# Source rows for the fourth tile: periodic split between TensorE picking and GpSimd gathering over six buffers

A Trainium2 kernel in raw Bass, reviewed for correctness before it was run.

## The reference

~~~python
import numpy as np
import jax
import jax.numpy as jnp
def _softmax(x, axis=-1):
    return jax.nn.softmax(x, axis=axis)
def _gelu(x):
    return jax.nn.gelu(x, approximate=True)
def _silu(x):
    return jax.nn.silu(x)
def _sigmoid(x):
    return jax.nn.sigmoid(x)
def _layernorm(x, axis=-1, eps=1e-05):
    m = jnp.mean(x, axis=axis, keepdims=True)
    v = jnp.var(x, axis=axis, keepdims=True)
    return (x - m) / jnp.sqrt(v + eps)
def _scatter_add(tgt, idx, src, axis=0):
    return tgt.at[idx].add(src)
def _segment_sum(src, seg, n):
    return jax.ops.segment_sum(src, seg, n)
kernel_name = 'mk_gnn_preln_d1_gnn_r32_d316df'
def setup_inputs(seed: int=0):
    np.random.seed(seed)
    _w = jnp.asarray
    def _rec_inputs():
        import jax
        import jax.numpy as jnp
        _gk = jax.random.key(seed)
        x = -0.0009044 + 1 * jax.random.normal(jax.random.fold_in(_gk, 1), (3125, 16), jnp.float32)
        src = jax.random.randint(jax.random.fold_in(_gk, 2), (100000,), 0, 3125, jnp.int32)
        dst = jnp.minimum((3125 * jax.random.uniform(jax.random.fold_in(_gk, 3), (100000,)) ** 2.0).astype(jnp.int32), 99999)
        _o = jnp.argsort(dst, stable=True)
        src = src[_o]
        dst = dst[_o]
        edge_attr_8 = 0.000398945 + 1.00003 * jax.random.normal(jax.random.fold_in(_gk, 11), (100000, 8), jnp.float32)
        return (x, src, dst, edge_attr_8)
    x, src, dst, edge_attr_8 = _rec_inputs()
    def _L0_gnn_setup():
        import jax, jax.numpy as jnp
        import numpy as np
        N_NODES = 3125
        N_EDGES = 25000
        IN_C = 16
        OUT_C = 16
        EDGE_DIM = 8
        HIDDEN = 64
        def _layernorm(h, w, b, eps=1e-05):
            mu = jnp.mean(h, axis=-1, keepdims=True)
            var = jnp.mean(jnp.square(h - mu), axis=-1, keepdims=True)
            return (h - mu) * jax.lax.rsqrt(var + eps) * w + b
        key = jax.random.key(seed)
        ks = jax.random.split(key, 12)
        x = jax.random.normal(ks[0], (N_NODES, IN_C), dtype=jnp.float32)
        edge_index = jax.random.randint(ks[1], (2, N_EDGES), 0, N_NODES, dtype=jnp.int64)
        edge_attr = jax.random.normal(ks[2], (N_EDGES, EDGE_DIM), dtype=jnp.float32)
        s1 = 1.0 / np.sqrt(EDGE_DIM)
        s2 = 1.0 / np.sqrt(HIDDEN)
        s3 = 1.0 / np.sqrt(IN_C)
        W1 = jax.random.uniform(ks[3], (EDGE_DIM, HIDDEN), jnp.float32, -s1, s1)
        b1 = jax.random.uniform(ks[4], (HIDDEN,), jnp.float32, -s1, s1)
        W2 = jax.random.uniform(ks[5], (HIDDEN, OUT_C * IN_C), jnp.float32, -s2, s2)
        b2 = jax.random.uniform(ks[6], (OUT_C * IN_C,), jnp.float32, -s2, s2)
        root = jax.random.uniform(ks[7], (IN_C, OUT_C), jnp.float32, -s3, s3)
        bias = jnp.zeros((OUT_C,), jnp.float32)
        ln_w = jnp.ones((OUT_C,), jnp.float32)
        ln_b = jnp.zeros((OUT_C,), jnp.float32)
        return {'x': x, 'edge_index': edge_index, 'edge_attr': edge_attr, 'W1': W1, 'b1': b1, 'W2': W2, 'b2': b2, 'root': root, 'bias': bias, 'ln_w': ln_w, 'ln_b': ln_b}
    _L0_gnn_all = _L0_gnn_setup()
    _L0_gnn_in = {k: v for k, v in _L0_gnn_all.items() if k in ('W1', 'b1', 'W2', 'b2', 'root', 'bias', 'ln_w', 'ln_b')}
    del _L0_gnn_all
    return {'x': x, 'src': src, 'dst': dst, 'edge_attr_8': edge_attr_8, 'L0_gnn_W1': _L0_gnn_in['W1'], 'L0_gnn_b1': _L0_gnn_in['b1'], 'L0_gnn_W2': _L0_gnn_in['W2'], 'L0_gnn_b2': _L0_gnn_in['b2'], 'L0_gnn_root': _L0_gnn_in['root'], 'L0_gnn_bias': _L0_gnn_in['bias'], 'L0_gnn_ln_w': _L0_gnn_in['ln_w'], 'L0_gnn_ln_b': _L0_gnn_in['ln_b']}
def reference(x, src, dst, edge_attr_8, L0_gnn_W1, L0_gnn_b1, L0_gnn_W2, L0_gnn_b2, L0_gnn_root, L0_gnn_bias, L0_gnn_ln_w, L0_gnn_ln_b):
    import jax
    import jax.numpy as jnp
    def _L0_gnn_ref(x, edge_index, edge_attr, W1, b1, W2, b2, root, bias, ln_w, ln_b):
        import jax, jax.numpy as jnp
        import numpy as np
        N_NODES = 3125
        N_EDGES = 25000
        IN_C = 16
        OUT_C = 16
        EDGE_DIM = 8
        HIDDEN = 64
        def _layernorm(h, w, b, eps=1e-05):
            mu = jnp.mean(h, axis=-1, keepdims=True)
            var = jnp.mean(jnp.square(h - mu), axis=-1, keepdims=True)
            return (h - mu) * jax.lax.rsqrt(var + eps) * w + b
        src = edge_index[0]
        dst = edge_index[1]
        h = jax.nn.silu(edge_attr @ W1 + b1)
        We = (h @ W2 + b2).reshape(-1, IN_C, OUT_C)
        msg = jnp.einsum('ei,eio->eo', x[src], We)
        summed = jax.ops.segment_sum(msg, dst, num_segments=N_NODES)
        cnt = jax.ops.segment_sum(jnp.ones_like(dst, dtype=x.dtype), dst, num_segments=N_NODES)
        aggr = summed / jnp.maximum(cnt, 1.0)[:, None]
        out = aggr + x @ root + bias
        out = _layernorm(out, ln_w, ln_b)
        return jax.nn.silu(out + x)
    edge_index = jnp.stack([src, dst])
    h = jnp.maximum(_layernorm(x, axis=-1), 0.0)
    x = x + _L0_gnn_ref(h, edge_index, edge_attr_8, L0_gnn_W1, L0_gnn_b1, L0_gnn_W2, L0_gnn_b2, L0_gnn_root, L0_gnn_bias, L0_gnn_ln_w, L0_gnn_ln_b)
    return x
_drawn_inputs = setup_inputs
def setup_inputs(seed=0):
    import zlib
    import numpy as np
    out = dict(_drawn_inputs(seed))
    spreads = {'L0_gnn_bias': (0.0, 0.1), 'L0_gnn_ln_w': (1.0, 0.2), 'L0_gnn_ln_b': (0.0, 0.1)}
    factors = {}
    for name, (base, spread) in spreads.items():
        noise = np.random.default_rng([zlib.crc32(name.encode()), seed]).standard_normal(out[name].shape)
        drawn = base * np.exp(spread * noise) if base else spread * noise
        out[name] = jnp.asarray(drawn.astype(out[name].dtype))
    for name, factor in factors.items():
        out[name] = (out[name] * factor).astype(out[name].dtype)
    return out
~~~

## The kernel before

This version passed the check below.

~~~python
import concourse.bass as bass
from concourse import mybir
from contextlib import ExitStack
P = 128
N_NODES = 3125
N_EDGES = 100000
C = 16
ED = 8
HID = 64
HALVES = P // HID
TILES = 4
GE = TILES * P
HE = GE // HALVES
NG = -(-N_EDGES // GE)
WINS = -(-N_NODES // P)
PAD_DST = WINS * P
POOL_TILES = TILES - 1
PE_TILE = TILES - 1
PAIR = 2
MC = 2 * C + 1
BANK = 512
WB = BANK // MC
BUFS = 6
PBUFS = BUFS // PAIR
LOW = 256
CHUNKS = LOW // P
HIGHS = -(-N_NODES // LOW)
SCALE = 2.0 ** 13
FLOOR = -8.0
EPS = 1e-5
def gnn_layer(nc, x, edge_t, edge_src, edge_dst, pick_src, dst_rows, w1, b1, w2, b2, root, rows, rows_one,
              x_table, span_table, out):
    fp32, i32, fp16, u8 = mybir.dt.float32, mybir.dt.int32, mybir.dt.float16, mybir.dt.uint8
    ALU, ACT, AX = mybir.AluOpType, mybir.ActivationFunctionType, mybir.AxisListType
    ROWS2 = NG // 2
    FULL = N_NODES // P
    REST = N_NODES - FULL * P
    KC = P // C
    CH = -(-WINS // KC)
    ROW_ONES = HALVES * ED
    with ExitStack() as ctx:
        def sb(name, shape, dt=fp32):
            return ctx.enter_context(nc.sbuf_tensor(name, shape, dt))
        def ps(name, shape):
            return ctx.enter_context(nc.psum_tensor(name, shape, fp32))
        def sem(name):
            return ctx.enter_context(nc.semaphore(name))
        x_in = sb("x_in", [P, WINS, C])
        xh = sb("xh", [P, WINS, C])
        xh_b = sb("xh_b", [P, WINS, C])
        sq = sb("sq", [P, WINS, C])
        cen = sb("cen", [P, WINS, C])
        root_part = sb("root_part", [P, WINS, C])
        stat = sb("stat", [P, 3, WINS])
        one = sb("one", [P, 1])
        eps = sb("eps", [P, 1])
        warm = sb("warm", [P, 1])
        row_params = sb("row_params", [P, 3, C])
        ident = sb("ident", [P, P])
        root_diag = sb("root_diag", [P, P])
        b2_diag = sb("b2_diag", [P, P])
        xT = sb("xT", [P, CH, P])
        node_i = sb("node_i", [P, WINS * P], i32)
        node_f = sb("node_f", [P, WINS * P])
        dst_sb = sb("dst_sb", [ROWS2, 2, GE], i32)
        span_f = sb("span_f", [ROWS2, 2, 2], i32)
        span_w = sb("span_w", [ROWS2, 2, 2], i32)
        spans = sb("spans", [1, NG * 2], i32)
        w1_diag = sb("w1_diag", [P, P])
        w2_diag = sb("w2_diag", [P, HALVES * C * C])
        xh_scaled = sb("xh_scaled", [P, WINS, C])
        pick_hi = sb("pick_hi", [P, CHUNKS, C, HIGHS], fp16)
        pick_lo = sb("pick_lo", [P, CHUNKS, C, HIGHS], fp16)
        lower_f = sb("lower_f", [HIGHS, C, HIGHS])
        lower = sb("lower", [HIGHS, C, HIGHS], fp16)
        byte_no = sb("byte_no", [P, CHUNKS], i32)
        ea = [sb(f"ea{i}", [P, HE]) for i in range(BUFS)]
        src_ix = [sb(f"src_ix{i}", [P, POOL_TILES], i32) for i in range(BUFS)]
        dst_ix = [sb(f"dst_ix{i}", [P, TILES], i32) for i in range(BUFS)]
        mx = [sb(f"mx{i}", [P, TILES, MC]) for i in range(BUFS)]
        pick_ix = [sb(f"pick_ix{i}", [P, PAIR * P], i32) for i in range(PBUFS)]
        low_hot = [sb(f"low_hot{i}", [P, CHUNKS, PAIR * P], fp16) for i in range(PBUFS)]
        high_hot = [sb(f"high_hot{i}", [HIGHS, PAIR * P], fp16) for i in range(PBUFS)]
        hT = [sb(f"hT{i}", [P, HE]) for i in range(2)]
        prod = [sb(f"prod{i}", [P, TILES, C, C]) for i in range(2)]
        apart = [sb(f"apart{i}", [P, TILES, P]) for i in range(3)]
        onehot = [sb(f"onehot{i}", [P, TILES, P]) for i in range(2)]
        onehot_x = sb("onehot_x", [P, TILES, P])
        acc = ps("acc", [P, 2 * BANK])
        hps = ps("hps", [P, BANK])
        picked = ps("picked", [P, BANK])
        we = [ps(f"we{i}", [P, TILES, C * C]) for i in range(2)]
        pT = we[0][:, 0:2, :].rearrange("p t c -> p (t c)")
        s_x = sem("s_x")
        s_par = sem("s_par")
        s_w = sem("s_w")
        s_dst = sem("s_dst")
        s_one = sem("s_one")
        s_fill = sem("s_fill")
        s_ones = sem("s_ones")
        s_warm = sem("s_warm")
        s_eaz = sem("s_eaz")
        s_eaf = sem("s_eaf")
        s_iota = sem("s_iota")
        s_id0 = sem("s_id0")
        s_id = sem("s_id")
        s_low = sem("s_low")
        s_byte = sem("s_byte")
        s_dz = sem("s_dz")
        s_diag = sem("s_diag")
        s_b2 = sem("s_b2")
        s_v = sem("s_v")
        s_var = sem("s_var")
        s_sd = sem("s_sd")
        s_xh = sem("s_xh")
        s_table = sem("s_table")
        s_tables = sem("s_tables")
        s_nodes = sem("s_nodes")
        s_xT = sem("s_xT")
        s_xTc = sem("s_xTc")
        s_root = sem("s_root")
        s_rootc = sem("s_rootc")
        s_spanw = sem("s_spanw")
        s_spand = sem("s_spand")
        s_span = sem("s_span")
        s_ea = [sem(f"s_ea{i}") for i in range(BUFS)]
        s_src = [sem(f"s_src{i}") for i in range(BUFS)]
        s_dst_ix = [sem(f"s_dst_ix{i}") for i in range(BUFS)]
        s_gath = [sem(f"s_gath{i}") for i in range(BUFS)]
        s_pix = [sem(f"s_pix{i}") for i in range(PBUFS)]
        s_hots = sem("s_hots")
        s_pick = sem("s_pick")
        s_sel = sem("s_sel")
        s_hps = sem("s_hps")
        s_h = sem("s_h")
        s_we = sem("s_we")
        s_prod = sem("s_prod")
        s_msg = sem("s_msg")
        s_ap = sem("s_ap")
        s_oh = sem("s_oh")
        s_first = sem("s_first")
        s_ohx = sem("s_ohx")
        s_scatx = sem("s_scatx")
        s_all = sem("s_all")
        s_xs = sem("s_xs")
        s_pre = sem("s_pre")
        s_act = sem("s_act")
        s_fin = sem("s_fin")
        s_out = sem("s_out")
        block = ctx.enter_context(nc.Block())
        ROUNDS = NG // BUFS
        def loop_groups(eng, step):
            for n in range(BUFS):
                step(n, n, n, 1)
            with eng.Fori(1, ROUNDS) as it:
                for b in range(BUFS):
                    step(it * BUFS + b, b, None, it + 1)
            for n in range(ROUNDS * BUFS, NG):
                step(n, n % BUFS, None, n // BUFS + 1)
        @block.sync
        def _(sp):
            sp.dma_start(x_in[:, :, :], x.rearrange("(w p) c -> p w c", p=P)).then_inc(s_x, 16)
            def load(n, b, early, k):
                if early is None:
                    sp.wait_ge(s_hps, n - BUFS + 1)
                sp.dma_start(ea[b][0:ROW_ONES, :], edge_t[bass.ds(n, 1), :, :].rearrange("a f e -> (a f) e")).then_inc(s_ea[b], 16)
                if early is None:
                    sp.wait_ge(s_gath[b], 16 * POOL_TILES * (k - 1))
                sp.dma_start(src_ix[b][:, :], edge_src[bass.ds(n, 1), :, :].rearrange("a p t -> (a p) t")).then_inc(s_src[b], 16)
                if early is None:
                    sp.wait_ge(s_h, n - BUFS + 3)
                sp.dma_start(dst_ix[b][:, :], edge_dst[bass.ds(n, 1), :, :].rearrange("a p t -> (a p) t")).then_inc(s_dst_ix[b], 16)
                if b % PAIR == 0:
                    q = b // PAIR
                    if early is None:
                        sp.wait_ge(s_pick, n - BUFS + 1)
                    sp.dma_start(pick_ix[q][:, :], pick_src[bass.ds(n, PAIR), :].rearrange("(a g) e -> a (g e)", a=1)
                                 .to_broadcast([P, PAIR * P])).then_inc(s_pix[q], 16)
            sp.wait_ge(s_eaz, BUFS)
            for n in range(BUFS):
                if n == 2:
                    sp.wait_ge(s_xh, 1)
                    sp.dma_start(x_table.rearrange("(w p) c -> p w c", p=P), xh[:, :, :]).then_inc(s_table, 16)
                load(n, n, n, 1)
            sp.wait_ge(s_spanw, 1)
            sp.dma_start(span_table.rearrange("(r k) -> r k", k=4), span_w[:, :, :].rearrange("r a b -> r (a b)")).then_inc(s_spand, 16)
            sp.wait_ge(s_spand, 16)
            sp.dma_start(spans[:, :], span_table.rearrange("(a k) -> a k", a=1)).then_inc(s_span, 16)
            with sp.Fori(1, ROUNDS) as it:
                for b in range(BUFS):
                    load(it * BUFS + b, b, None, it + 1)
            for n in range(ROUNDS * BUFS, NG):
                load(n, n % BUFS, None, n // BUFS + 1)
            sp.wait_ge(s_table, 16)
            sp.wait_ge(s_fin, 1)
            sp.dma_start(out[0:FULL * P, :].rearrange("(w p) c -> p w c", p=P), cen[:, 0:FULL, :]).then_inc(s_out, 16)
            sp.dma_start(out[FULL * P:N_NODES, :], cen[0:REST, FULL, :]).then_inc(s_out, 16)
            sp.wait_ge(s_out, 32)
        @block.gpsimd
        def _(pool):
            for b in range(BUFS):
                nc.gpsimd.memset(ea[b][:, :], 0.0).then_inc(s_eaz, 1)
            nc.gpsimd.memset(root_diag[:, :], 0.0).then_inc(s_dz, 1)
            nc.gpsimd.memset(b2_diag[:, :], 0.0).then_inc(s_dz, 1)
            nc.gpsimd.memset(ident[:, :], 0.0).then_inc(s_id0, 1)
            nc.gpsimd.memset(lower_f[:, :, :], FLOOR).then_inc(s_id0, 1)
            nc.gpsimd.iota(byte_no[:, :], pattern=[[P, CHUNKS]], base=0, channel_multiplier=1).then_inc(s_byte, 1)
            pool.wait_ge(s_id0, 2)
            nc.gpsimd.affine_select(out=ident[:, :], in_=ident[:, :], compare_op=ALU.not_equal, fill=1.0,
                                    base=0, pattern=[[-1, P]], channel_multiplier=1).then_inc(s_id, 1)
            nc.gpsimd.affine_select(out=lower_f[:, :, :], in_=lower_f[:, :, :], compare_op=ALU.not_equal, fill=0.0,
                                    base=0, pattern=[[0, C], [-1, HIGHS]], channel_multiplier=1).then_inc(s_low, 1)
            nc.gpsimd.iota(node_i[:, :], pattern=[[1, WINS * P]], base=0, channel_multiplier=0).then_inc(s_iota, 1)
            added = pool.alloc_register("groups_added")
            pool.reg_mov(added, 3)
            pool.wait_ge(s_table, 16)
            def gather(n, b, early, k):
                if early is None and not isinstance(n, int):
                    so_far = pool.snap(added, min_val=1, max_val=NG)
                    filled = pool.snap(16 * k)
                    pool.wait_ge(s_src[b], filled)
                    pool.wait_ge(s_pick, so_far)
                    pool.reg_add(added, added, 1)
                else:
                    pool.wait_ge(s_src[b], 16 * k)
                    if early is None:
                        pool.wait_ge(s_pick, n - BUFS + 3)
                for t in range(POOL_TILES):
                    pool.indirect_dma_start(
                        out=mx[b][:, t, C + 1:MC], out_offset=None, in_=x_table,
                        in_offset=bass.IndirectOffsetOnAxis(ap=src_ix[b][:, t:t + 1], axis=0)).then_inc(s_gath[b], 16)
            loop_groups(pool, gather)
        @block.scalar
        def _(act):
            act.wait_ge(s_one, 2)
            nc.scalar.activation(warm[:, 0:1], one[:, :], ACT.Sqrt).then_inc(s_warm, 1)
            act.dma_start(dst_sb[:, :, :], dst_rows.rearrange("(r h) e -> r h e", h=2)).then_inc(s_dst, 16)
            act.dma_start(row_params[:, :, :], rows).then_inc(s_par, 16)
            act.wait_ge(s_fill, 2)
            for h in range(HALVES):
                act.dma_start(w1_diag[h * ED:(h + 1) * ED, h * HID:(h + 1) * HID], w1).then_inc(s_w, 16)
                act.dma_start(w1_diag[ROW_ONES:ROW_ONES + 1, h * HID:(h + 1) * HID], b1).then_inc(s_w, 16)
                act.dma_start(w2_diag[h * HID:(h + 1) * HID, h * C * C:(h + 1) * C * C], w2).then_inc(s_w, 16)
            act.wait_ge(s_eaz, BUFS)
            for b in range(BUFS):
                act.dma_start(ea[b][ROW_ONES:ROW_ONES + 1, :], rows_one).then_inc(s_eaf, 16)
            act.wait_ge(s_var, 1)
            nc.scalar.activation(stat[:, 1, :], stat[:, 0, :], ACT.Sqrt, scale=1.0 / C, bias=eps[:, :]).then_inc(s_sd, 1)
            act.wait_ge(s_dz, 2)
            for k in range(KC):
                act.dma_start(root_diag[k * C:(k + 1) * C, k * C:(k + 1) * C], root).then_inc(s_diag, 16)
            for k in range(KC):
                act.dma_start(b2_diag[k * C:(k + 1) * C, k * C:(k + 1) * C], b2).then_inc(s_b2, 16)
            act.wait_ge(s_span, 16)
            act.wait_ge(s_nodes, 1)
            made = act.alloc_register("windows_made")
            act.reg_mov(made, 1)
            windows = act.alloc_register("windows_begun")
            act.reg_mov(windows, 1)
            def one_hots(hot, away, b, w):
                for t in range(TILES):
                    nc.scalar.activation(away[:, t, :], node_f[:, bass.ds(w * P, P)], ACT.Abs,
                                         bias=dst_ix[b][:, t:t + 1], scale=-1.0).then_inc(s_ap, 1)
                act.wait_ge(s_ap, act.snap(windows, min_val=1, max_val=NG * WINS) * TILES)
                act.reg_add(windows, windows, 1)
                return nc.scalar.activation(hot[:, :, :], away[:, :, :], ACT.Relu, bias=one[:, :], scale=-1.0)
            def further(n, b, lo):
                hi = act.value_load(spans[0:1, bass.ds(2 * n + 1, 1)], min_val=0, max_val=WINS - 1)
                with act.If(hi - lo):
                    with act.Fori(lo + 1, hi + 1) as w:
                        act.wait_ge(s_scatx, act.snap(made, min_val=1, max_val=NG * WINS))
                        one_hots(onehot_x, apart[2], b, w).then_inc(s_ohx, 1)
                        act.reg_add(made, made, 1)
            def hidden(n, b, early):
                act.wait_ge(s_hps, n + 1)
                if early is None or early >= 2:
                    act.wait_ge(s_we, n - 1)
                nc.scalar.activation(hT[b % 2][:, :], hps[:, 0:HE], ACT.Silu).then_inc(s_h, 1)
            def step(n, b, early, k):
                if not (isinstance(n, int) and n == NG - 1):
                    hidden(n + 1, (b + 1) % BUFS, early + 1 if early is not None and early < BUFS - 1 else None)
                lo = act.value_load(spans[0:1, bass.ds(2 * n, 1)], min_val=0, max_val=WINS - 1)
                act.wait_ge(s_dst_ix[b], 16 * k)
                if early is None or early >= 2:
                    act.wait_ge(s_first, n - 1)
                one_hots(onehot[b % 2], apart[b % 2], b, lo).then_inc(s_oh, 1)
                further(n, b, lo)
            hidden(0, 0, 0)
            loop_groups(act, step)
            act.wait_ge(s_warm, 1)
            nc.scalar.activation(warm[:, 0:1], one[:, :], ACT.Sqrt).then_inc(s_warm, 1)
            act.wait_ge(s_var, 2)
            nc.scalar.activation(stat[:, 1, :], stat[:, 0, :], ACT.Sqrt, scale=1.0 / C, bias=eps[:, :]).then_inc(s_sd, 1)
            act.wait_ge(s_warm, 2)
            nc.scalar.activation(warm[:, 0:1], one[:, :], ACT.Silu).then_inc(s_warm, 1)
            act.wait_ge(s_pre, 1)
            nc.scalar.activation(sq[:, :, :], cen[:, :, :], ACT.Silu).then_inc(s_act, 1)
        @block.tensor
        def _(pe):
            def node_product(table, diag, nth):
                flat = table[:, :, :].rearrange("p w c -> p (w c)")
                for k in range(CH):
                    cols = min(P, WINS * C - k * P)
                    nc.tensor.transpose(pT[0:cols, k * P:(k + 1) * P], flat[:, k * P:k * P + cols],
                                        ident[:, :]).then_inc(s_xT, 1)
                pe.wait_ge(s_xTc, nth)
                for k in range(CH):
                    cols = min(P, WINS * C - k * P)
                    nc.tensor.matmul(pT[:, k * P:k * P + cols], xT[0:cols, k, :], diag[0:cols, 0:cols],
                                     start=True, stop=True).then_inc(s_root, 1)
            pe.wait_ge(s_xh, 1)
            pe.wait_ge(s_id, 1)
            pe.wait_ge(s_diag, 16 * KC)
            node_product(xh, root_diag, 1)
            pe.sem_inc(s_scatx, 1)
            def hidden(n, b, early, k):
                pe.wait_ge(s_ea[b], 16 * k)
                if early is None or early >= 1:
                    pe.wait_ge(s_h, n)
                nc.tensor.matmul(hps[:, 0:HE], w1_diag[:, :], ea[b][:, :], start=True, stop=True).then_inc(s_hps, 1)
            def edge_matrices(n, b, early):
                pe.wait_ge(s_h, n + 1)
                if early is None or early >= 2:
                    pe.wait_ge(s_prod, n - 1)
                for j in range(TILES // HALVES):
                    last = nc.tensor.matmul(we[b % 2][:, HALVES * j:HALVES * (j + 1), :], hT[b % 2][:, j * P:(j + 1) * P],
                                            w2_diag[:, :], start=True, stop=True)
                last.then_inc(s_we, 1)
            def pick(n, b, early):
                q, at = b // PAIR, (b % PAIR) * P
                if b % PAIR == 0:
                    pe.wait_ge(s_hots, n // PAIR + 1 if isinstance(n, int) else (n - b) // PAIR + (b // PAIR + 1))
                if early is None or early >= 1:
                    pe.wait_ge(s_sel, n)
                to = picked[:, 0:C * HIGHS]
                for c in range(CHUNKS):
                    for part in (pick_hi, pick_lo):
                        nc.tensor.matmul(to, low_hot[q][:, c, at:at + P], part[:, c, :, :],
                                         start=(c == 0 and part is pick_hi), stop=False)
                nc.tensor.matmul(to, high_hot[q][:, at:at + P], lower[:, :, :], start=False, stop=True).then_inc(s_pick, 1)
            def add_window(hot, b, w):
                at = w * MC + ((w + (BANK // 32 - WB)) // (BANK // 32)) * (BANK - WB * MC)
                for t in range(TILES):
                    last = nc.tensor.matmul(acc[:, bass.ds(at, MC)], hot[:, t, :], mx[b][:, t, :],
                                            start=False, stop=False, skip_group_check=True)
                return last
            def scatter(n, b):
                lo = pe.value_load(spans[0:1, bass.ds(2 * n, 1)], min_val=0, max_val=WINS - 1)
                hi = pe.value_load(spans[0:1, bass.ds(2 * n + 1, 1)], min_val=0, max_val=WINS - 1)
                pe.wait_ge(s_msg, n + 1)
                pe.wait_ge(s_oh, n + 1)
                add_window(onehot[b % 2], b, lo).then_inc(s_first, 1)
                with pe.If(hi - lo):
                    with pe.Fori(lo + 1, hi + 1) as w:
                        pe.reg_add(done, done, 1)
                        pe.wait_ge(s_ohx, pe.snap(done, min_val=1, max_val=NG * WINS))
                        add_window(onehot_x, b, w).then_inc(s_scatx, 1)
            pe.wait_ge(s_w, 16 * 3 * HALVES)
            pe.wait_ge(s_eaf, 16 * BUFS)
            pe.wait_ge(s_ones, 1 + BUFS)
            pe.wait_ge(s_tables, 3)
            pe.wait_ge(s_span, 16)
            pe.wait_ge(s_rootc, 1)
            done = pe.alloc_register("windows_done")
            pe.reg_mov(done, 0)
            hidden(0, 0, 0, 1)
            pick(0, 0, 0)
            edge_matrices(0, 0, 0)
            hidden(1, 1, 1, 1)
            pick(1, 1, 1)
            def step(n, b, early, k):
                left = NG - 1 - n if isinstance(n, int) else NG
                def ahead(m):
                    at = (b + m) % BUFS
                    new = early + m if early is not None and early + m < BUFS else None
                    return n + m, at, new
                if left >= 1:
                    edge_matrices(*ahead(1))
                if left >= 2:
                    hidden(*ahead(2), k + 1 if b + 2 >= BUFS else k)
                scatter(n, b)
                if left >= 2:
                    pick(*ahead(2))
            loop_groups(pe, step)
            pe.drain().then_inc(s_all, 1)
            pe.wait_ge(s_xs, 1)
            pe.wait_ge(s_b2, 16 * KC)
            node_product(sq, b2_diag, 2)
        @block.vector
        def _(dve):
            chain = [0]
            def link(ins):
                chain[0] += 1
                ins.then_inc(s_v, 1)
                dve.wait_ge(s_v, chain[0])
            def wide(ap, k=C):
                return ap.rearrange("p (w a) -> p w a", a=1).to_broadcast([P, WINS, k])
            def param(k):
                return row_params[:, k:k + 1, :].to_broadcast([P, WINS, C])
            def norm(dst, src, nth):
                link(nc.vector.tensor_reduce(stat[:, 0, :], src, axis=AX.X, op=ALU.add))
                link(nc.vector.scalar_tensor_tensor(dst, wide(stat[:, 0, :]), -1.0 / C, src, ALU.mult, ALU.add))
                link(nc.vector.tensor_tensor(sq[:, :, :], dst, dst, ALU.mult))
                nc.vector.tensor_reduce(stat[:, 0, :], sq[:, :, :], axis=AX.X, op=ALU.add).then_inc(s_var, 1)
                dve.wait_ge(s_sd, nth)
                link(nc.vector.reciprocal(stat[:, 2, :], stat[:, 1, :]))
            def copy_transposed(nth):
                full = (WINS * C) // P
                rest = WINS * C - full * P
                dve.wait_ge(s_xT, CH * nth)
                nc.vector.tensor_copy(xT[:, 0:full, :], pT[:, 0:full * P].rearrange("p (k n) -> p k n", n=P))
                nc.vector.tensor_copy(xT[0:rest, full, :], pT[0:rest, full * P:(full + 1) * P]).then_inc(s_xTc, 1)
                dve.wait_ge(s_root, CH * nth)
                return pT[:, 0:WINS * C].rearrange("p (w c) -> p w c", c=C)
            nc.vector.memset(one[:, :], 1.0).then_inc(s_one, 1)
            nc.vector.memset(eps[:, :], EPS).then_inc(s_one, 1)
            nc.vector.memset(w1_diag[:, :], 0.0).then_inc(s_fill, 1)
            nc.vector.memset(w2_diag[:, :], 0.0).then_inc(s_fill, 1)
            dve.wait_ge(s_x, 16)
            norm(cen[:, :, :], x_in[:, :, :], 1)
            nc.vector.scalar_tensor_tensor(xh[:, :, :], cen[:, :, :], 0.0, wide(stat[:, 2, :]),
                                           ALU.max, ALU.mult).then_inc(s_xh, 1)
            dve.wait_ge(s_dst, 16)
            nc.vector.tensor_reduce(span_f[:, :, 0], dst_sb[:, :, :], axis=AX.X, op=ALU.min)
            link(nc.vector.tensor_reduce(span_f[:, :, 1], dst_sb[:, :, :], axis=AX.X, op=ALU.max))
            link(nc.vector.tensor_scalar(span_f[:, :, :], span_f[:, :, :], float(N_NODES - 1), None, ALU.min))
            nc.vector.tensor_scalar(span_w[:, :, :], span_f[:, :, :], P.bit_length() - 1, None,
                                    ALU.arith_shift_right).then_inc(s_spanw, 1)
            dve.wait_ge(s_xh, 1)
            link(nc.vector.tensor_scalar(xh_scaled[:, :, :], xh[:, :, :], SCALE, None, ALU.mult))
            nc.vector.memset(pick_hi[:, :, :, :], 0.0)
            link(nc.vector.memset(pick_lo[:, :, :, :], 0.0))
            for c in range(CHUNKS):
                n_high = len(range(c, WINS, CHUNKS))
                of = xh_scaled[:, c:WINS:CHUNKS, :].rearrange("p w c -> p c w")
                link(nc.vector.tensor_copy(pick_hi[:, c, :, 0:n_high], of))
                nc.vector.tensor_tensor(pick_lo[:, c, :, 0:n_high], of, pick_hi[:, c, :, 0:n_high],
                                        ALU.subtract).then_inc(s_tables, 1)
            dve.wait_ge(s_low, 1)
            nc.vector.tensor_copy(lower[:, :, :], lower_f[:, :, :]).then_inc(s_tables, 1)
            nc.vector.memset(acc[:, :], 0.0).then_inc(s_ones, 1)
            for b in range(BUFS):
                nc.vector.memset(mx[b][:, :, C:C + 1], 1.0).then_inc(s_ones, 1)
            of_root = copy_transposed(1)
            dve.wait_ge(s_par, 16)
            nc.vector.tensor_tensor(root_part[:, :, :], of_root, param(0), ALU.add).then_inc(s_rootc, 1)
            dve.wait_ge(s_iota, 1)
            nc.vector.tensor_copy(node_f[:, :], node_i[:, :]).then_inc(s_nodes, 1)
            link(nc.vector.tensor_tensor(xh_b[:, :, :], xh[:, :, :], param(2), ALU.add))
            def pick_hots(n, b, early, k):
                q = b // PAIR
                dve.wait_ge(s_pix[q], 16 * k)
                if early is None:
                    dve.wait_ge(s_pick, n - BUFS + PAIR)
                byte = pick_ix[q][:, :].bitcast(u8).rearrange("p (e k) -> p k e", k=4)
                for c in range(CHUNKS):
                    nc.vector.tensor_scalar(low_hot[q][:, c, :], byte[:, 0, :], byte_no[:, c:c + 1], 1.0 / SCALE,
                                            ALU.is_equal, ALU.mult)
                nc.vector.tensor_scalar(high_hot[q][:, :], byte[0:HIGHS, 1, :], byte_no[0:HIGHS, 0:1], None,
                                        ALU.is_equal).then_inc(s_hots, 1)
            def select(n, b):
                dve.wait_ge(s_pick, n + 1)
                nc.vector.tensor_reduce(mx[b][:, PE_TILE, C + 1:MC],
                                        picked[:, 0:C * HIGHS].rearrange("p (c h) -> p c h", h=HIGHS),
                                        axis=AX.X, op=ALU.max).then_inc(s_sel, 1)
            dve.wait_ge(s_byte, 1)
            pick_hots(0, 0, 0, 1)
            select(0, 0)
            def step(n, b, early, k):
                last = isinstance(n, int) and n == NG - 1
                nb = (b + 1) % BUFS
                dve.wait_ge(s_gath[b], 16 * POOL_TILES * k)
                dve.wait_ge(s_sel, n + 1)
                dve.wait_ge(s_we, n + 1)
                xs = mx[b][:, :, C + 1:MC].rearrange("p t (a c) -> p t a c", a=1).to_broadcast([P, TILES, C, C])
                nc.vector.tensor_tensor(prod[b % 2][:, :, :, :], we[b % 2][:, :, :].rearrange("p t (o i) -> p t o i", i=C),
                                        xs, ALU.mult).then_inc(s_prod, 1)
                if b % PAIR == 0 and not (isinstance(n, int) and n + PAIR >= NG):
                    pb = (b + PAIR) % BUFS
                    pearly = early + PAIR if early is not None and early + PAIR < BUFS else None
                    pick_hots(n + PAIR, pb, pearly, k + 1 if pb == 0 else k)
                dve.wait_ge(s_prod, n + 1)
                nc.vector.tensor_reduce(mx[b][:, :, 0:C], prod[b % 2][:, :, :, :], axis=AX.X, op=ALU.add).then_inc(s_msg, 1)
                if not last:
                    select(n + 1, nb)
            loop_groups(dve, step)
            dve.wait_ge(s_first, NG)
            dve.wait_ge(s_all, 1)
            first_bank = acc[:, 0:WB * MC].rearrange("p (w c) -> p w c", c=MC)
            second_bank = acc[:, BANK:BANK + (WINS - WB) * MC].rearrange("p (w c) -> p w c", c=MC)
            nc.vector.tensor_copy(sq[:, 0:WB, :], first_bank[:, :, C + 1:MC])
            nc.vector.tensor_copy(sq[:, WB:WINS, :], second_bank[:, :, C + 1:MC]).then_inc(s_xs, 1)
            nc.vector.tensor_scalar(stat[:, 0, 0:WB], first_bank[:, :, C], 1.0, None, ALU.max)
            link(nc.vector.tensor_scalar(stat[:, 0, WB:WINS], second_bank[:, :, C], 1.0, None, ALU.max))
            link(nc.vector.reciprocal(stat[:, 2, :], stat[:, 0, :]))
            nc.vector.tensor_copy(cen[:, 0:WB, :], first_bank[:, :, 0:C])
            link(nc.vector.tensor_copy(cen[:, WB:WINS, :], second_bank[:, :, 0:C]))
            of_b2 = copy_transposed(2)
            link(nc.vector.tensor_tensor(cen[:, :, :], of_b2, cen[:, :, :], ALU.add))
            link(nc.vector.tensor_tensor(cen[:, :, :], cen[:, :, :], wide(stat[:, 2, :]), ALU.mult))
            link(nc.vector.tensor_tensor(root_part[:, :, :], cen[:, :, :], root_part[:, :, :], ALU.add))
            norm(cen[:, :, :], root_part[:, :, :], 2)
            link(nc.vector.tensor_tensor(cen[:, :, :], cen[:, :, :], wide(stat[:, 2, :]), ALU.mult))
            link(nc.vector.tensor_tensor(cen[:, :, :], cen[:, :, :], param(1), ALU.mult))
            nc.vector.tensor_tensor(cen[:, :, :], cen[:, :, :], xh_b[:, :, :], ALU.add).then_inc(s_pre, 1)
            dve.wait_ge(s_act, 1)
            nc.vector.tensor_tensor(cen[:, :, :], sq[:, :, :], x_in[:, :, :], ALU.add).then_inc(s_fin, 1)
def kernel(x, src, dst, edge_attr_8, L0_gnn_W1, L0_gnn_b1, L0_gnn_W2, L0_gnn_b2, L0_gnn_root, L0_gnn_bias,
           L0_gnn_ln_w, L0_gnn_ln_b):
    import numpy as np
    import concourse.bacc as bacc
    from concourse.bass_utils import run_bass_kernel_spmd as run
    pad = NG * GE - N_EDGES
    src_p = np.pad(np.asarray(src), (0, pad)).reshape(NG, TILES, P)
    dst_p = np.pad(np.asarray(dst), (0, pad), constant_values=PAD_DST).reshape(NG, TILES, P)
    ea_p = np.pad(np.asarray(edge_attr_8), ((0, pad), (0, 0))).reshape(NG, TILES // HALVES, HALVES, P, ED)
    arrays = {
        "x": np.pad(np.asarray(x), ((0, WINS * P - N_NODES), (0, 0))),
        "edge_t": ea_p.transpose(0, 2, 4, 1, 3).reshape(NG, HALVES * ED, HE),
        "edge_src": src_p[:, :POOL_TILES].transpose(0, 2, 1),
        "edge_dst": dst_p.transpose(0, 2, 1),
        "pick_src": src_p[:, PE_TILE],
        "dst_rows": dst_p.reshape(NG, GE),
        "w1": np.asarray(L0_gnn_W1),
        "b1": np.asarray(L0_gnn_b1)[None, :],
        "w2": np.asarray(L0_gnn_W2).reshape(HID, C, C).transpose(0, 2, 1).reshape(HID, C * C),
        "b2": np.asarray(L0_gnn_b2).reshape(C, C),
        "root": np.asarray(L0_gnn_root),
        "rows": np.broadcast_to(np.stack([np.asarray(L0_gnn_bias), np.asarray(L0_gnn_ln_w), np.asarray(L0_gnn_ln_b)]),
                                (P, 3, C)),
        "rows_one": np.ones((1, HE), np.float32),
    }
    arrays = {k: np.ascontiguousarray(v) for k, v in arrays.items()}
    nc = bacc.Bacc("TRN2", target_bir_lowering=False, num_devices=1)
    aps = {k: nc.dram_tensor(k, v.shape, mybir.dt.from_np(v.dtype), kind="ExternalInput").ap() for k, v in arrays.items()}
    x_table = nc.dram_tensor("x_table", (WINS * P, C), mybir.dt.float32, kind="Internal").ap()
    span_table = nc.dram_tensor("span_table", (NG * 2,), mybir.dt.int32, kind="Internal").ap()
    out = nc.dram_tensor("out", (N_NODES, C), mybir.dt.float32, kind="ExternalOutput").ap()
    gnn_layer(nc, x_table=x_table, span_table=span_table, out=out, **aps)
    return run(nc, [arrays], core_ids=[0]).results[0]["out"]
~~~

## The change

Every group used to have three tiles of source rows gathered by GpSimd and the fourth picked by one-hot matmuls. The new pattern `PICKED = (1, 1, 0, 1, 1, 0)` picks the fourth tile in only four groups of six and lets GpSimd gather all four tiles in the other two, which moves work off TensorE and VectorE. Pick counters now advance four per round, and the index pairs are packed on the host into dense rows. The gather's buffer guard moves from `s_pick` to `s_we`, because a pick no longer happens in every group.

~~~diff
--- before.py
+++ after.py
@@ -13,16 +13,17 @@
 HE = GE // HALVES
 NG = -(-N_EDGES // GE)
 WINS = -(-N_NODES // P)
 PAD_DST = WINS * P
-POOL_TILES = TILES - 1
+PICKED = (1, 1, 0, 1, 1, 0)
 PE_TILE = TILES - 1
 PAIR = 2
 MC = 2 * C + 1
 BANK = 512
 WB = BANK // MC
-BUFS = 6
-PBUFS = BUFS // PAIR
+BUFS = len(PICKED)
+PICKS = sum(PICKED)
+PBUFS = PICKS // PAIR
 LOW = 256
 CHUNKS = LOW // P
 HIGHS = -(-N_NODES // LOW)
 SCALE = 2.0 ** 13
@@ -74,9 +75,9 @@
         lower_f = sb("lower_f", [HIGHS, C, HIGHS])
         lower = sb("lower", [HIGHS, C, HIGHS], fp16)
         byte_no = sb("byte_no", [P, CHUNKS], i32)
         ea = [sb(f"ea{i}", [P, HE]) for i in range(BUFS)]
-        src_ix = [sb(f"src_ix{i}", [P, POOL_TILES], i32) for i in range(BUFS)]
+        src_ix = [sb(f"src_ix{i}", [P, TILES], i32) for i in range(BUFS)]
         dst_ix = [sb(f"dst_ix{i}", [P, TILES], i32) for i in range(BUFS)]
         mx = [sb(f"mx{i}", [P, TILES, MC]) for i in range(BUFS)]
         pick_ix = [sb(f"pick_ix{i}", [P, PAIR * P], i32) for i in range(PBUFS)]
         low_hot = [sb(f"low_hot{i}", [P, CHUNKS, PAIR * P], fp16) for i in range(PBUFS)]
@@ -148,8 +149,19 @@
         s_fin = sem("s_fin")
         s_out = sem("s_out")
         block = ctx.enter_context(nc.Block())
         ROUNDS = NG // BUFS
+        def ahead(n, b, early, k, m):
+            new = early + m if early is not None and early + m < BUFS else None
+            return n + m, (b + m) % BUFS, new, k + (b + m) // BUFS
+        def picks_before(b, k):
+            return (k - 1) * PICKS + sum(PICKED[:b])
+        def pair_of(b):
+            return sum(PICKED[:b]) // PAIR
+        def opens_pair(b):
+            return PICKED[b] and sum(PICKED[:b]) % PAIR == 0
+        def pool_tiles(b):
+            return TILES - PICKED[b]
         def loop_groups(eng, step):
             for n in range(BUFS):
                 step(n, n, n, 1)
             with eng.Fori(1, ROUNDS) as it:
@@ -164,18 +176,18 @@
                 if early is None:
                     sp.wait_ge(s_hps, n - BUFS + 1)
                 sp.dma_start(ea[b][0:ROW_ONES, :], edge_t[bass.ds(n, 1), :, :].rearrange("a f e -> (a f) e")).then_inc(s_ea[b], 16)
                 if early is None:
-                    sp.wait_ge(s_gath[b], 16 * POOL_TILES * (k - 1))
+                    sp.wait_ge(s_gath[b], 16 * pool_tiles(b) * (k - 1))
                 sp.dma_start(src_ix[b][:, :], edge_src[bass.ds(n, 1), :, :].rearrange("a p t -> (a p) t")).then_inc(s_src[b], 16)
                 if early is None:
                     sp.wait_ge(s_h, n - BUFS + 3)
                 sp.dma_start(dst_ix[b][:, :], edge_dst[bass.ds(n, 1), :, :].rearrange("a p t -> (a p) t")).then_inc(s_dst_ix[b], 16)
-                if b % PAIR == 0:
-                    q = b // PAIR
+                if opens_pair(b):
+                    q = pair_of(b)
                     if early is None:
-                        sp.wait_ge(s_pick, n - BUFS + 1)
-                    sp.dma_start(pick_ix[q][:, :], pick_src[bass.ds(n, PAIR), :].rearrange("(a g) e -> a (g e)", a=1)
+                        sp.wait_ge(s_hots, (k - 2) * PBUFS + (q + 1))
+                    sp.dma_start(pick_ix[q][:, :], pick_src[bass.ds((k - 1) * PBUFS + q, 1), :]
                                  .to_broadcast([P, PAIR * P])).then_inc(s_pix[q], 16)
             sp.wait_ge(s_eaz, BUFS)
             for n in range(BUFS):
                 if n == 2:
@@ -218,15 +230,15 @@
                 if early is None and not isinstance(n, int):
                     so_far = pool.snap(added, min_val=1, max_val=NG)
                     filled = pool.snap(16 * k)
                     pool.wait_ge(s_src[b], filled)
-                    pool.wait_ge(s_pick, so_far)
+                    pool.wait_ge(s_we, so_far)
                     pool.reg_add(added, added, 1)
                 else:
                     pool.wait_ge(s_src[b], 16 * k)
                     if early is None:
-                        pool.wait_ge(s_pick, n - BUFS + 3)
-                for t in range(POOL_TILES):
+                        pool.wait_ge(s_we, n - BUFS + 3)
+                for t in range(pool_tiles(b)):
                     pool.indirect_dma_start(
                         out=mx[b][:, t, C + 1:MC], out_offset=None, in_=x_table,
                         in_offset=bass.IndirectOffsetOnAxis(ap=src_ix[b][:, t:t + 1], axis=0)).then_inc(s_gath[b], 16)
             loop_groups(pool, gather)
@@ -270,23 +282,23 @@
                     with act.Fori(lo + 1, hi + 1) as w:
                         act.wait_ge(s_scatx, act.snap(made, min_val=1, max_val=NG * WINS))
                         one_hots(onehot_x, apart[2], b, w).then_inc(s_ohx, 1)
                         act.reg_add(made, made, 1)
-            def hidden(n, b, early):
+            def hidden(n, b, early, k):
                 act.wait_ge(s_hps, n + 1)
                 if early is None or early >= 2:
                     act.wait_ge(s_we, n - 1)
                 nc.scalar.activation(hT[b % 2][:, :], hps[:, 0:HE], ACT.Silu).then_inc(s_h, 1)
             def step(n, b, early, k):
                 if not (isinstance(n, int) and n == NG - 1):
-                    hidden(n + 1, (b + 1) % BUFS, early + 1 if early is not None and early < BUFS - 1 else None)
+                    hidden(*ahead(n, b, early, k, 1))
                 lo = act.value_load(spans[0:1, bass.ds(2 * n, 1)], min_val=0, max_val=WINS - 1)
                 act.wait_ge(s_dst_ix[b], 16 * k)
                 if early is None or early >= 2:
                     act.wait_ge(s_first, n - 1)
                 one_hots(onehot[b % 2], apart[b % 2], b, lo).then_inc(s_oh, 1)
                 further(n, b, lo)
-            hidden(0, 0, 0)
+            hidden(0, 0, 0, 1)
             loop_groups(act, step)
             act.wait_ge(s_warm, 1)
             nc.scalar.activation(warm[:, 0:1], one[:, :], ACT.Sqrt).then_inc(s_warm, 1)
             act.wait_ge(s_var, 2)
@@ -317,22 +329,22 @@
                 pe.wait_ge(s_ea[b], 16 * k)
                 if early is None or early >= 1:
                     pe.wait_ge(s_h, n)
                 nc.tensor.matmul(hps[:, 0:HE], w1_diag[:, :], ea[b][:, :], start=True, stop=True).then_inc(s_hps, 1)
-            def edge_matrices(n, b, early):
+            def edge_matrices(n, b, early, k):
                 pe.wait_ge(s_h, n + 1)
                 if early is None or early >= 2:
                     pe.wait_ge(s_prod, n - 1)
                 for j in range(TILES // HALVES):
                     last = nc.tensor.matmul(we[b % 2][:, HALVES * j:HALVES * (j + 1), :], hT[b % 2][:, j * P:(j + 1) * P],
                                             w2_diag[:, :], start=True, stop=True)
                 last.then_inc(s_we, 1)
-            def pick(n, b, early):
-                q, at = b // PAIR, (b % PAIR) * P
-                if b % PAIR == 0:
-                    pe.wait_ge(s_hots, n // PAIR + 1 if isinstance(n, int) else (n - b) // PAIR + (b // PAIR + 1))
-                if early is None or early >= 1:
-                    pe.wait_ge(s_sel, n)
+            def pick(n, b, early, k):
+                q, at = pair_of(b), (sum(PICKED[:b]) % PAIR) * P
+                if opens_pair(b):
+                    pe.wait_ge(s_hots, (k - 1) * PBUFS + (q + 1))
+                if b or early is None:
+                    pe.wait_ge(s_sel, picks_before(b, k))
                 to = picked[:, 0:C * HIGHS]
                 for c in range(CHUNKS):
                     for part in (pick_hi, pick_lo):
                         nc.tensor.matmul(to, low_hot[q][:, c, at:at + P], part[:, c, :, :],
@@ -363,25 +375,21 @@
             pe.wait_ge(s_rootc, 1)
             done = pe.alloc_register("windows_done")
             pe.reg_mov(done, 0)
             hidden(0, 0, 0, 1)
-            pick(0, 0, 0)
-            edge_matrices(0, 0, 0)
+            pick(0, 0, 0, 1)
+            edge_matrices(0, 0, 0, 1)
             hidden(1, 1, 1, 1)
-            pick(1, 1, 1)
+            pick(1, 1, 1, 1)
             def step(n, b, early, k):
                 left = NG - 1 - n if isinstance(n, int) else NG
-                def ahead(m):
-                    at = (b + m) % BUFS
-                    new = early + m if early is not None and early + m < BUFS else None
-                    return n + m, at, new
                 if left >= 1:
-                    edge_matrices(*ahead(1))
+                    edge_matrices(*ahead(n, b, early, k, 1))
                 if left >= 2:
-                    hidden(*ahead(2), k + 1 if b + 2 >= BUFS else k)
+                    hidden(*ahead(n, b, early, k, 2))
                 scatter(n, b)
-                if left >= 2:
-                    pick(*ahead(2))
+                if left >= 2 and PICKED[(b + 2) % BUFS]:
+                    pick(*ahead(n, b, early, k, 2))
             loop_groups(pe, step)
             pe.drain().then_inc(s_all, 1)
             pe.wait_ge(s_xs, 1)
             pe.wait_ge(s_b2, 16 * KC)
@@ -447,43 +455,41 @@
             dve.wait_ge(s_iota, 1)
             nc.vector.tensor_copy(node_f[:, :], node_i[:, :]).then_inc(s_nodes, 1)
             link(nc.vector.tensor_tensor(xh_b[:, :, :], xh[:, :, :], param(2), ALU.add))
             def pick_hots(n, b, early, k):
-                q = b // PAIR
+                q = pair_of(b)
                 dve.wait_ge(s_pix[q], 16 * k)
                 if early is None:
-                    dve.wait_ge(s_pick, n - BUFS + PAIR)
+                    dve.wait_ge(s_pick, (k - 2) * PICKS + (sum(PICKED[:b]) + PAIR))
                 byte = pick_ix[q][:, :].bitcast(u8).rearrange("p (e k) -> p k e", k=4)
                 for c in range(CHUNKS):
                     nc.vector.tensor_scalar(low_hot[q][:, c, :], byte[:, 0, :], byte_no[:, c:c + 1], 1.0 / SCALE,
                                             ALU.is_equal, ALU.mult)
                 nc.vector.tensor_scalar(high_hot[q][:, :], byte[0:HIGHS, 1, :], byte_no[0:HIGHS, 0:1], None,
                                         ALU.is_equal).then_inc(s_hots, 1)
-            def select(n, b):
-                dve.wait_ge(s_pick, n + 1)
+            def select(n, b, early, k):
+                dve.wait_ge(s_pick, picks_before(b, k) + 1)
                 nc.vector.tensor_reduce(mx[b][:, PE_TILE, C + 1:MC],
                                         picked[:, 0:C * HIGHS].rearrange("p (c h) -> p c h", h=HIGHS),
                                         axis=AX.X, op=ALU.max).then_inc(s_sel, 1)
             dve.wait_ge(s_byte, 1)
             pick_hots(0, 0, 0, 1)
-            select(0, 0)
+            select(0, 0, 0, 1)
             def step(n, b, early, k):
-                last = isinstance(n, int) and n == NG - 1
-                nb = (b + 1) % BUFS
-                dve.wait_ge(s_gath[b], 16 * POOL_TILES * k)
-                dve.wait_ge(s_sel, n + 1)
+                left = NG - 1 - n if isinstance(n, int) else NG
+                dve.wait_ge(s_gath[b], 16 * pool_tiles(b) * k)
+                if PICKED[b]:
+                    dve.wait_ge(s_sel, picks_before(b, k) + 1)
                 dve.wait_ge(s_we, n + 1)
                 xs = mx[b][:, :, C + 1:MC].rearrange("p t (a c) -> p t a c", a=1).to_broadcast([P, TILES, C, C])
                 nc.vector.tensor_tensor(prod[b % 2][:, :, :, :], we[b % 2][:, :, :].rearrange("p t (o i) -> p t o i", i=C),
                                         xs, ALU.mult).then_inc(s_prod, 1)
-                if b % PAIR == 0 and not (isinstance(n, int) and n + PAIR >= NG):
-                    pb = (b + PAIR) % BUFS
-                    pearly = early + PAIR if early is not None and early + PAIR < BUFS else None
-                    pick_hots(n + PAIR, pb, pearly, k + 1 if pb == 0 else k)
+                if left >= 2 and opens_pair((b + 2) % BUFS):
+                    pick_hots(*ahead(n, b, early, k, 2))
                 dve.wait_ge(s_prod, n + 1)
                 nc.vector.tensor_reduce(mx[b][:, :, 0:C], prod[b % 2][:, :, :, :], axis=AX.X, op=ALU.add).then_inc(s_msg, 1)
-                if not last:
-                    select(n + 1, nb)
+                if left >= 1 and PICKED[(b + 1) % BUFS]:
+                    select(*ahead(n, b, early, k, 1))
             loop_groups(dve, step)
             dve.wait_ge(s_first, NG)
             dve.wait_ge(s_all, 1)
             first_bank = acc[:, 0:WB * MC].rearrange("p (w c) -> p w c", c=MC)
@@ -513,14 +519,15 @@
     pad = NG * GE - N_EDGES
     src_p = np.pad(np.asarray(src), (0, pad)).reshape(NG, TILES, P)
     dst_p = np.pad(np.asarray(dst), (0, pad), constant_values=PAD_DST).reshape(NG, TILES, P)
     ea_p = np.pad(np.asarray(edge_attr_8), ((0, pad), (0, 0))).reshape(NG, TILES // HALVES, HALVES, P, ED)
+    picked = src_p[[n for n in range(NG) if PICKED[n % BUFS]], PE_TILE]
     arrays = {
         "x": np.pad(np.asarray(x), ((0, WINS * P - N_NODES), (0, 0))),
         "edge_t": ea_p.transpose(0, 2, 4, 1, 3).reshape(NG, HALVES * ED, HE),
-        "edge_src": src_p[:, :POOL_TILES].transpose(0, 2, 1),
+        "edge_src": src_p.transpose(0, 2, 1),
         "edge_dst": dst_p.transpose(0, 2, 1),
-        "pick_src": src_p[:, PE_TILE],
+        "pick_src": np.pad(picked, ((0, -len(picked) % PAIR), (0, 0))).reshape(-1, PAIR * P),
         "dst_rows": dst_p.reshape(NG, GE),
         "w1": np.asarray(L0_gnn_W1),
         "b1": np.asarray(L0_gnn_b1)[None, :],
         "w2": np.asarray(L0_gnn_W2).reshape(HID, C, C).transpose(0, 2, 1).reshape(HID, C * C),
~~~

## The check

The check is the build for the chip, then a run in the instruction-level simulator with its race detector on. The run must end, and the outputs must be finite and agree with the reference within bounds. The ways it can end:

A. it passes
B. a data race: two accesses to the same memory (SBUF, PSUM or DRAM) that nothing orders, a PSUM bank conflict among them
C. a semaphore race: a wait that different increments can meet, or an increment or clear that is not ordered with a wait and can change what the wait sees
D. deadlock or hang: instructions wait on each other for ever, whether the build finds the cycle, the simulator stops, or the run times out
E. NaN or inf turns up in an output or on the way
F. wrong values: finite, but they differ from the reference by more than the check allows
G. a read of memory that was never written or still holds another tile's data, or an access out of bounds
H. the build refuses the kernel: no space, an operand or instruction that the hardware rules do not allow, or a check of the builder such as low-precision accumulation
I. the chip stops the program with an error

## The review, before the run

Constants: NG = 196, BUFS = 6, PICKS = 4, PBUFS = 2, ROUNDS = 32. The runtime loop covers n = 6..191 and the tail is n = 192..195 (b = 0..3, k = 33). Prefix sums of `PICKED` are 0, 1, 2, 2, 3, 4. Pairs therefore open at b = 0 (q = 0) and b = 3 (q = 1).

**`mx[b]` reuse (riskiest).**
- GpSimd now waits `s_we` ≥ n−3, through `added`, which starts at 3 for n = 6 and rises by one per group. The tail uses `n - BUFS + 3`.
- That count means `edge_matrices(n-4)`, issued in PE step n−5, has finished. `scatter(n-6)` is in PE step n−6, earlier in the same in-order stream, and it waits `s_msg` for group n−6. Both PE's and VectorE's reads of the old buffer are therefore over.
- `select(n)` waits for pick n, issued after `scatter(n-2)`, so its write to tile 3 is also safe.
- Buffers 2 and 5 are always gathered in full and the others always get tile 3 from `select`. Every column is written before it is read.

**`s_gath[b]`.** SP waits `16 * pool_tiles(b) * (k - 1)` and VectorE waits `16 * pool_tiles(b) * k`. These match 3 or 4 gathers per use, since `pool_tiles` depends on b alone. The next round's gathers follow both waits, through `s_src` and through `s_we`.

**`pick_ix[q]`.** SP waits `s_hots` ≥ (k−2)·2+q+1, which is exactly the previous use of slot q. The increment sits on the last of three VectorE operations. PE already relied on that in-order completion to read `low_hot`.

**`low_hot` / `high_hot`, now two slots.**
- `pick_hots` waits `s_pick` ≥ (k−2)·4+2 for b = 0 and (k−2)·4+4 for b = 3. Those are the second pick of the same slot one round earlier.
- At VectorE step 4 the call is `pick_hots(6, 0, None, 2)`, which waits `s_pix[0]` ≥ 32 and `s_pick` ≥ 2.

**`picked` bank.**
- Pick waits `s_sel` ≥ `picks_before`, and select waits `s_pick` ≥ `picks_before + 1`, so the two alternate strictly.
- Groups 0, 1, 3, 4, 6 give `s_sel` thresholds none, 1, 2, 3, 4 and `s_pick` thresholds 1 to 5.

**VectorE with no `s_sel` wait (b = 2, 5).** That wait used to sit before each write of `prod[b % 2]`. `s_we` ≥ n+1 covers the hazard: `edge_matrices(n)` follows `scatter(n-2)`, which waited for the reduction that read that buffer.

**Deadlock.**
- The hots for group m are made in VectorE step m−2, before that step's `s_msg`. PE picks m at the end of step m−2, after waiting for that `s_msg`. The select for m runs at the end of VectorE step m−1.
- SP loads the index pair behind `s_h` ≥ m−3, reached in ScalarE step m−5. The `s_hots` it needs dates from step m−8. No cycle appears.

**Tail.**
- Picks total 32·4+3 = 131. Group 195 waits `s_sel` ≥ 128+2+1 = 131.
- Pair openings total 66. `pick(195)` waits `s_hots` ≥ 66, and `pick_hots(195)` waits `s_pick` ≥ 128 and `s_pix[1]` ≥ 528, which is 33 loads.
- PE steps 190, 191 and 193 issue picks 192, 193 and 195. VectorE steps 191, 192 and 194 issue the matching selects.

**Host layout.** The 131 picked rows are padded to 132 and reshaped to 66×256. The loop index `(k - 1) * PBUFS + q` reaches 63 and the tail uses 64 and 65. Row order equals pick order, and the offset `at` follows the same parity. `edge_src` is [196, 128, 4], matching `src_ix`.

**Other checks.** `ahead` reproduces the old early and k rules for `hidden`. PSUM allocation is unchanged and SBUF use falls. The pick arithmetic is untouched.

The least trusted place is the `s_we` guard on the gathers, with register pressure from the extra wait expressions second. The first closes by PE program order. The second shows nothing concrete.

Chances: A 90%, B 3%, C 1%, D 2%, E 0.5%, F 1%, G 1%, H 1%, I 0.5%.

Forecast: A.

## The result

The version passed the check.

## Why

The version passed. In every six groups the change removes two increments each from `s_pick` and `s_sel` (six become four) and one from `s_hots` (three become two), so every wait on those counts had to be restated or replaced. The waits hold as follows.

**Buffer `mx[b]`.**
- The gather for group n now waits on `s_we` through `pool.wait_ge(s_we, so_far)`, with `added` starting at 3 for n = 6. The threshold is n−3, met when `edge_matrices(n-4)` completes.
- PE step n−5 issues that product, and `scatter(n-6)`, the last reader of the old buffer, stands in step n−6. The Trainium skill page "TensorE: Matmul & The Clock Gate" states that matmuls start and complete in program order.
- VectorE's work on group n−6 is covered because that scatter waited on `s_msg`.
- A threshold one lower would name `edge_matrices(n-5)`, issued in step n−6 before the scatter. The gather could then overwrite rows still being read (not run).
- Keeping the old wait on `s_pick` would have stopped the kernel. Group 16 would need 13 picks. The thirteenth is `pick(18)`, which stands after `scatter(16)` in PE code, and that scatter needs the gather of group 16 (counted, not run).

**Gather counts.** A buffer receives 3 or 4 gathers per use according to `PICKED[b]`. Both waits use `pool_tiles(b)`, which depends only on b, so the product with k is exact. A uniform 4 in SP's wait would leave it waiting for 64 at group 6 on a buffer that has received 48 (not run).

**`pick_ix`, `low_hot` and `high_hot`, two slots.**
- SP's `sp.wait_ge(s_hots, (k - 2) * PBUFS + (q + 1))` names the previous use of slot q. The increment sits on the last of the three VectorE readers, which run in order.
- VectorE's wait on `s_pick` is (k−2)·4+2 for slot 0 and (k−2)·4+4 for slot 1. Each is the second pick from that slot one round earlier.

**Bank `picked`.** The PE waits for `picks_before(b, k)` selections, and VectorE waits for `picks_before(b, k) + 1` picks. They alternate, and positions 2 and 5 leave both counts alone.

**`prod` at positions 2 and 5.** VectorE no longer waits on `s_sel` there. `dve.wait_ge(s_we, n + 1)` still orders the write after the reduction of group n−2, because `edge_matrices(n)` follows `scatter(n-2)`, which waited on that reduction's `s_msg`. Without this chain the `dve.wait_ge(s_prod, n + 1)` of the step before would still stand between that read and the write, because it waits on the product of group n−1, which VectorE issues after that reduction.

**Tail.** There are 131 picks and 66 pairs. The host pads 131 rows to 132 and reshapes them to 66 rows of 256, and the last load index is (33−1)·2+1 = 65. A missing pad row would make the reshape fail (not run).

The pass shows that this run ended, raised no race and gave values within bounds. It does not show which order satisfied the detector at each place, or whether the split is faster. No run with a part removed is shown, so the account rests on counting.

## On a chip

Nothing shown ran on a chip, so timing and the gain from the split are open. The guard on `mx` rests on matmuls completing in program order, which the skill page on TensorE supports. The guard on `pick_ix` rests on VectorE finishing its three operations in order, which the code assumes and no chip run confirms here.

## The review in hindsight

The forecast was right. The deciding step was the reading of the new gather guard: "That count means `edge_matrices(n-4)`, issued in PE step n−5, has finished", followed by placing `scatter(n-6)` earlier in the same in-order stream. That turned a changed semaphore into an argument about who had last read the buffer.

The other useful step was asking what the removed `s_sel` wait had protected at positions 2 and 5, and finding the path through `s_we`, `scatter(n-2)` and `s_msg`. The tail counts of 131 and 66 closed the off-by-one risk.

No flaw affects the verdict. The line "Group 195 waits `s_sel` ≥ 128+2+1 = 131" does not say that this is VectorE's step; the PE's own wait in `pick(195)` is 130. Both thresholds are met.

## What to carry to other kernels

When an event stops happening on every trip, list every wait on its counter and restate each threshold by the events that still occur, or move the wait to a counter that advances every trip. For a moved wait, find the last reader of the buffer on each engine and check that the new increment cannot fire before that read has completed; a later place in the code is not enough where completion can be out of order, as with DMAs. For a wait that is dropped, ask which other hazard it was covering. Then count the totals in the tail, where a partial period ends.
